# A change to a kernel

A Trainium2 kernel in raw Bass. Each change is traced through the code before it is run; then its result is given, and at the end why.

## The inputs

The reference program's inputs, by name, type and shape:

~~~text
x: float32 [16, 128, 128]
ctx_1024: float32 [16, 128, 128]
g_xattn: float32 [2]
g_ffn: float32 [2]
L0_xattn_w_q: float32 [128, 128]
L0_xattn_b_q: float32 [128]
L0_xattn_w_k: float32 [128, 128]
L0_xattn_b_k: float32 [128]
L0_xattn_w_v: float32 [128, 128]
L0_xattn_b_v: float32 [128]
L0_xattn_w_o: float32 [128, 128]
L0_xattn_b_o: float32 [128]
L0_ffn_gate_w: float32 [128, 64]
L0_ffn_shared_gate_w: float32 [128, 1]
L0_ffn_shared_gate_up_w: float32 [128, 512]
L0_ffn_shared_down_w: float32 [256, 128]
L0_ffn_expert_gate_up_w: float32 [64, 128, 128]
L0_ffn_expert_down_w: float32 [64, 64, 128]
L1_xattn_Wq: float32 [128, 128]
L1_xattn_bq: float32 [128]
L1_xattn_Wk: float32 [128, 128]
L1_xattn_bk: float32 [128]
L1_xattn_Wv: float32 [128, 128]
L1_xattn_bv: float32 [128]
L1_xattn_Wo: float32 [128, 128]
L1_xattn_bo: float32 [128]
L1_ffn_W: float32 [128, 128]
L1_ffn_b: float32 [128]
L1_ffn_V_r: float32 [128, 32]
L1_ffn_C: float32 [128, 32]
~~~

## The kernel

This version passes the check below. Parts that the changes do not touch are left out, as marked.

~~~python
from contextlib import ExitStack
import numpy as np
import concourse.bass as bass
from concourse import mybir
F32 = mybir.dt.float32
F16 = mybir.dt.float16
BF16 = mybir.dt.bfloat16
I32 = mybir.dt.int32
ALU = mybir.AluOpType
ACT = mybir.ActivationFunctionType
AXX = mybir.AxisListType.X
P = 128
NB = 16
D = 128
T = NB * P
HEADS, DH = 16, 8
G = 4
J = 4
SCALE = float(DH) ** -0.5
EXPERTS, TOPK, CAP = 64, 8, 64
# ... lines 21 to 23 left out
EG = 16
NG = EXPERTS // EG
DIG = 8
CH = NG * DIG
# ... lines 28 to 35 stand in the diff
    c[:, C_ID:C_ID + P] = np.eye(P)
# ... lines 37 to 50 stand in the diff
            return es.enter_context(nc.sbuf_tensor(name, shape, dt))
        def sem(name):
            return es.enter_context(nc.semaphore(name))
        bank = [es.enter_context(nc.psum_tensor(f"bank{i}", [P, 512], F32)) for i in range(8)]
        table = nc.dram_tensor("token_table", (T + 1, ROW), F32).ap()
# ... lines 56 to 75 stand in the diff
        negid_b = sb("negid_b", [P, P], BF16)
        tri_b = sb("tri_b", [P, P], BF16)
        ones_d = sb("ones_d", [P, G, 32])
        ident = CON[:, C_ID:C_ID + P]
# ... lines 80 to 87 stand in the diff
        KS = sb("KS", [P, 2, G, P], F16)
        VM = sb("VM", [P, 2, G, D])
        VM_p = VM[:, :, :, :].rearrange("p b g d -> p b (g d)")
        VM_blocks = [bass.AP(v.tensor, v.offset, [v.ap[0], [32, J], [D + DH, G], [1, DH]]) for v in (VM_p[:, 0, :], VM_p[:, 1, :])]
        NM = sb("NM", [P, G, J], BF16)
        E = STORE_B[:, :].rearrange("p (g n) -> p g n", g=G)
        RD = sb("RD", [P, D])
        CN = sb("CN", [P, 2, D])
        STATS = sb("STATS", [P, 2, 6])
        MV = sb("MV", [P, NB, 2])
        MV_now = sb("MV_now", [P, 2])
        RS3 = sb("RS3", [P, NB, 1])
        RS = RS3[:, :, 0]
        VE = sb("VE", [P, NB])
        NW = sb("NW", [P, 2, NB])
        TB = sb("TB", [P, NB, ROW])
        XNT = sb("XNT", [P, T])
        GW = sb("GW", [P, EXPERTS + 1])
        SGU = sb("SGU", [P, 2 * FS])
        SD = sb("SD", [P, 2, D])
        EGU = sb("EGU", [P, EXPERTS, 2 * FE])
        ED = sb("ED", [P, EXPERTS // 2, D])
        ROUTE = sb("ROUTE", [P, 4, NB, EXPERTS])
        LG = ROUTE[:, 0, :, :]
        LM = sb("LM", [P, NB, EXPERTS])
        MASK = sb("MASK", [P, NB, EXPERTS], BF16)
        POS = ROUTE[:, 1, :, :]
# ... lines 115 to 117 left out
        TOP = sb("TOP", [P, NB, 8])
        SUMS = sb("SUMS", [P, NB])
        SG = sb("SG", [P, NB])
        HOT = BIG[:, :].bitcast(F16).rearrange("p (w n e s) -> p w n e s", w=2, n=NB, s=DIG)
        GA = BIG[:, :].rearrange("p (c r) -> p c r", r=ROW)
# ... lines 123 to 135 left out
        HS = STORE_B[:, 1024:2048].rearrange("p (c n) -> p c n", c=2)
# ... lines 137 to 142 left out
        FVC = sb("FVC", [32, 2, D])
        zrow = sb("zrow", [1, ROW])
# ... lines 145 to 159 stand in the diff
        aggr_done, rs_step, rs_ready = sem("aggr_done"), sem("rs_step"), sem("rs_ready")
        zero_set, zero_st = sem("zero_set"), sem("zero_st")
        m_xn, m_tr, m_xt = sem("m_xn"), sem("m_tr"), sem("m_xt")
        m_lg, m_lgc, m_sub, m_exp, m_step, m_mask = (sem(n) for n in ("m_lg", "m_lgc", "m_sub", "m_exp", "m_step", "m_mask"))
        m_sg = sem("m_sg")
        m_pos, m_hot, m_ids, m_idx = sem("m_pos"), sem("m_hot"), sem("m_ids"), sem("m_idx")
        m_tab, m_tabw = sem("m_tab"), sem("m_tabw")
        g_in = [sem(f"g_in{g}") for g in range(NG)]
        g_tr, g_xt, g_up, g_tanh, g_h1, g_act, g_dn, g_yt, g_bk, g_ys, g_wd, g_own = (
            sem(n) for n in ("g_tr", "g_xt", "g_up", "g_tanh", "g_h1", "g_act", "g_dn", "g_yt", "g_bk", "g_ys", "g_wd", "g_own"))
        y_st = sem("y_st")
        h_mm, h_tanh, h_h1, h_act, h_dn, h_sh, h_x = (sem(n) for n in ("h_mm", "h_tanh", "h_h1", "h_act", "h_dn", "h_sh", "h_x"))
        p_in = [sem(f"p_in{i}") for i in range(4)]
        p_sum, p_x, p_st, p_mv = sem("p_sum"), sem("p_x"), sem("p_st"), sem("p_mv")
        f_w, f_wf, f_xn, f_tr, f_xt, f_mm, f_x = (sem(n) for n in ("f_w", "f_wf", "f_xn", "f_tr", "f_xt", "f_mm", "f_x"))
        f_st = [sem("f_st0"), sem("f_st1")]
        x_v = x.rearrange("(n p) d -> p n d", p=P)
        ctx_v = ctx.rearrange("(n p) d -> n p d", p=P)
# ... lines 178 to 180 left out
        def wait(eng, semaphore, value):
            if isinstance(value, int) and value <= 0:
                return
            eng.wait_ge(semaphore, value)
        def over_batches(eng, layer, step):
            def pair(i, last):
                for p in range(2):
                    step(i, p, NB * layer + 2 * i + p, last)
# ... lines 189 to 191 left out
            pair(NB // 2 - 1, True)
        block = es.enter_context(nc.Block())
# ... lines 194 to 200 stand in the diff
                b = i * 2 + p
                sp.dma_start(CXB[:, p, :], ctx_v[b, :, :]).then_inc(cx_in[p], 16)
            for p in range(2):
# ... lines 204 to 212 stand in the diff
            sp.dma_start(EGU[:, :, :], egu.rearrange("e h f -> h e f")).then_inc(ld_moe, 16)
            sp.dma_start(ED[:, :, :], edown.rearrange("(k u) i h -> (u i) k h", u=2)).then_inc(ld_moe, 16)
            sp.wait_ge(zero_set, 2)
            for n in range(4):
                sp.dma_start(parts_z[:, n * 4096:(n + 1) * 4096], ZERO).then_inc(zero_st, 16)
            sp.dma_start(table[0:1, :], zrow[:, :]).then_inc(zero_st, 16)
            with sp.Fori(1, NB // 2) as i:
                for p in range(2):
                    ctx_tile(i, p, i * 2 + p, False)
            sp.wait_ge(m_tab, 1)
            sp.dma_start(table[1:T + 1, :].rearrange("(n p) r -> p n r", p=P), TB[:, :, :]).then_inc(m_tabw, 16)
            for p in range(2):
                ctx_tile(0, p, NB + p, False)
            sp.wait_ge(y_st, 16 * CH)
            for n in range(NB):
                wait(sp, p_sum, n - 3)
                sp.dma_start(PART[:, n % 4, :], parts_v[n, :, :]).then_inc(p_in[n % 4], 16)
            with sp.Fori(1, NB // 2) as i:
                for p in range(2):
                    ctx_tile(i, p, i * 2 + (NB + p), False)
            for m in range(4):
                sp.wait_ge(f_x, m + 1)
                sp.dma_start(out_v[m], OT[:, m % 2, :, :]).then_inc(f_st[m % 2], 16)
            for s in f_st:
                sp.wait_ge(s, 32)
# ... lines 238 to 252 stand in the diff
            for g in range(NG):
                pool.wait_ge(m_idx, 1)
# ... lines 255 to 264 left out
                                            YS[:, c, :], None, bounds_check=T * TOPK - 1,
                                            oob_is_err=False).then_inc(y_st, 16)
# ... lines 267 to 308 stand in the diff
                                   start=True, stop=True)
                mm.then_inc(max_mm, 1)
            def scores(p, g, B):
                wait(pe, exp_done, B * 4 + (g - 1))
                t = bank[2 + g % 2]
                pe.matmul(t[:, :], KS[:, p, g, :], QM[:, p, g, :, :], start=True, stop=False)
                wait(pe, max_got, B * 4 + (g + 1))
                for j in range(J):
                    mm = pe.matmul(t[:, j * P:(j + 1) * P], NM[:, g, j:j + 1].to_broadcast([P, P]), negid_b[:, :],
                                   start=False, stop=(j == J - 1))
                mm.then_inc(score_mm, 1)
            def weighted(p, g, B):
                if g == 0:
                    wait(pe, ctx_done, B - 1)
                    wait(pe, v_done, B + 1)
                wait(pe, exp_done, B * 4 + (g + 1))
                acc = bank[5 + p]
                for j in range(J):
                    pe.matmul(acc[32 * j:32 * j + 32, 0:P], VM[:, p, g, 32 * j:32 * j + 32],
                              E[:, g, j * P:(j + 1) * P], start=(g == 0), stop=(g == G - 1), skip_group_check=True)
                for j in range(J):
                    mm = pe.matmul(acc[32 * j:32 * j + 32, P:2 * P], ones_d[:, g, :], E[:, g, j * P:(j + 1) * P],
                                   start=False, stop=(g == G - 1), skip_group_check=True)
                mm.then_inc(pv_mm, 1)
# ... lines 333 to 358 stand in the diff
                def step(i, p, B, last):
                    q = 1 - p
                    end = last and p == 1
                    first = isinstance(i, int) and i == 0 and p == 0
                    for g in range(G):
                        if g < 2:
                            max_pass(p, g + 2, B)
                        elif not end:
# ... lines 367 to 369 left out
                        elif not end:
                            scores(q, 0, B + 1)
                        if g > 0:
# ... lines 373 to 388 stand in the diff
                                o_project(layer, q, B - 1, x_done, B - 1)
                        if layer == 0 and first and g == 0:
                            pe.wait_ge(bias_set, 3)
                over_batches(pe, layer, step)
                weighted(1, G - 1, B0 + NB - 1)
                o_project(layer, 1, B0 + NB - 1, x_done, B0 + NB - 1)
            attention(0)
            for m in range(4):
                pe.wait_ge(m_xn, m + 1)
                pe.wait_ge(x_done, NB)
                for n in range(4):
                    mm = pe.transpose(bank[m][:, n * P:(n + 1) * P], TB[:, 4 * m + n, 0:D], ident)
                mm.then_inc(m_tr, 1)
            pe.wait_ge(ld_moe, 80)
            for m in range(4):
                pe.wait_ge(m_xt, m + 1)
                for n in range(4):
                    t = 4 * m + n
                    mm = pe.matmul(bank[4 + m][:, n * 65:(n + 1) * 65], XNT[:, t * P:(t + 1) * P], GW[:, :],
                                   start=True, stop=True)
                mm.then_inc(m_lg, 1)
# ... lines 410 to 418 left out
            def shared_down(m):
# ... lines 420 to 422 left out
                for n in range(4):
                    for c in range(2):
                        mm = pe.matmul(bank[4][:, n * P:(n + 1) * P], HS[:, c, n * P:(n + 1) * P], SD[:, c, :],
# ... lines 426 to 429 left out
            for h in range(2):
                pe.matmul(bank[6 + h][:, :], tri_b[:, :], MASK[:, 8 * h:8 * h + 8, :], start=True, stop=False)
                for t in range(8 * h + 7):
                    lo = max(8 * h, t + 1)
                    n = 8 * h + 8 - lo
                    mm = pe.matmul(bank[6 + h][:, (lo - 8 * h) * 64:512], ones_b[:, :],
# ... lines 436 to 438 left out
            for t in range(NB):
                pe.wait_ge(m_hot, t + 1)
                for g in range(NG):
                    mm = pe.matmul(bank[5][:, g * P:(g + 1) * P], HOT[:, 0, t, EG * g:EG * g + EG, :],
# ... lines 443 to 448 left out
            def expert_in(g):
                pe.wait_ge(g_in[g], 16 * DIG)
                for h in range(2):
# ... lines 452 to 455 left out
                    for s in range(4):
                        mm = pe.transpose(bank[h][:, s * P:(s + 1) * P], GA[:, g * DIG + 4 * h + s, 0:D], ident)
                    mm.then_inc(g_tr, 1)
            def expert_up(g):
# ... lines 460 to 462 left out
                for k in range(EG // 2):
                    for w in range(2):
                        for u in range(2):
                            e = 2 * k + u
                            mm = pe.matmul(bank[2 + w][64 * u:64 * u + 64, k * CAP:(k + 1) * CAP],
# ... lines 468 to 470 left out
            def expert_down(g):
# ... lines 472 to 477 left out
                for u in range(2):
                    o = bank[4 + u][:, :].rearrange("p (s k a) -> p s k a", s=DIG, k=EG // 2)
                    for k in range(EG // 2):
                        mm = pe.matmul(o[:, :, k, :], ED[64 * u:64 * u + 64, g * (EG // 2) + k, :],
# ... lines 482 to 484 left out
            def expert_back(g):
                pe.wait_ge(g_yt, g + 1)
                for h in range(2):
# ... lines 488 to 491 left out
                    for s in range(4):
                        mm = pe.transpose(bank[6 + h][:, s * P:(s + 1) * P],
                                          YT[:, 4 * h + s, :, :, :].rearrange("p k u a -> p (k u a)"), ident)
                    mm.then_inc(g_bk, 1)
# ... lines 496 to 503 left out
            for m in range(4):
# ... lines 505 to 507 left out
                pe.wait_ge(x_done, 2 * NB)
                for n in range(4):
                    mm = pe.transpose(bank[m % 2][:, n * P:(n + 1) * P], TB[:, 4 * m + n, 0:D], ident)
                mm.then_inc(f_tr, 1)
                pe.wait_ge(f_xt, m + 1)
                if m >= 2:
                    pe.wait_ge(f_x, m - 1)
                for n in range(4):
# ... lines 516 to 560 stand in the diff
                act.activation(E[:, g, :], bank[2 + g % 2][:, :], ACT.Exp, scale=SCALE).then_inc(exp_done, 1)
# ... lines 562 to 590 stand in the diff
                act.wait_ge(m_tr, m + 1)
                act.activation(XNT[:, m * 512:(m + 1) * 512], bank[m][:, :], ACT.Copy).then_inc(m_xt, 1)
            act.wait_ge(m_sub, 1)
            act.activation(LM[:, :, :], LM[:, :, :], ACT.Exp).then_inc(m_exp, 1)
            act.activation(SG[:, :], SG[:, :], ACT.Tanh, scale=0.5).then_inc(m_exp, 1)
            for m in range(4):
                for c in range(2):
# ... lines 598 to 600 left out
                    act.activation(TS_[:, c, :], bank[c][:, :], ACT.Tanh, scale=0.5).then_inc(h_tanh, 1)
            for g in range(NG):
                for h in range(2):
# ... lines 604 to 606 left out
                    act.activation(XG[:, g % 2, 4 * h:4 * h + 4, :], bank[h][:, :].rearrange("p (s n) -> p s n", s=4),
                                   ACT.Copy).then_inc(g_xt, 1)
# ... lines 609 to 611 left out
                act.activation(TG[:, :], bank[2][:, :], ACT.Tanh, scale=0.5).then_inc(g_tanh, 1)
# ... lines 613 to 615 left out
                for u in range(2):
                    act.activation(YT[:, :, :, u, :], bank[4 + u][:, :].rearrange("p (s k a) -> p s k a", s=DIG, a=DIG),
                                   ACT.Copy).then_inc(g_own, 1)
# ... lines 619 to 621 left out
            for m in range(4):
                act.wait_ge(f_tr, m + 1)
                act.activation(XNT[:, m * 512:(m + 1) * 512], bank[m % 2][:, :], ACT.Copy).then_inc(f_xt, 1)
        @block.vector
        def _(dve):
            steps_taken = [0]
            def rsqrt_of_variances(lo, hi):
                def link(ins):
                    steps_taken[0] += 1
                    ins.then_inc(rs_step, 1)
                    dve.wait_ge(rs_step, steps_taken[0])
                c = slice(lo, hi)
                link(dve.tensor_scalar(VE[:, c], MV[:, c, 1], EPS, None, ALU.add))
                link(dve.tensor_scalar(RS[:, c].bitcast(I32), VE[:, c].bitcast(I32), -0.5, RSQRT_SEED, ALU.mult, ALU.add))
                for n in range(3):
# ... lines 637 to 639 left out
                    ins = dve.scalar_tensor_tensor(out=RS[:, c], in0=NW[:, 1, c], scalar=1.5, in1=RS[:, c],
                                                   op0=ALU.add, op1=ALU.mult)
                    if n < 2:
                        link(ins)
                ins.then_inc(rs_ready, 1)
            def normalised(i, p, B):
                wait(dve, tr_mm, B - 1)
# ... lines 647 to 660 stand in the diff
                if n >= 2:
                    dve.wait_ge(mv_done, n - 1)
# ... lines 663 to 665 left out
                if n == 3:
# ... lines 667 to 669 left out
                    for p in range(2):
                        normalised(0, p, p)
# ... lines 672 to 677 stand in the diff
            def output_biases():
                dve.wait_ge(bias_mm, 1)
                dve.wait_ge(ld_b, 32)
                dve.tensor_tensor(WF[:, :], bank[6][:, 2 * D:3 * D], FWT[:, :], ALU.add).then_inc(bias_set, 1)
# ... lines 682 to 719 stand in the diff
                dve.reciprocal(RD[:, :], bank[5 + p][:, D:2 * D]).then_inc(recip_done, 1)
            def normalise_context(p, B):
                wait(dve, recip_done, B + 1)
                wait(dve, o_mm, B - 1)
                dve.tensor_tensor(CN[:, p, :], bank[5 + p][:, 0:D], RD[:, :], ALU.mult).then_inc(ctx_done, 1)
            def residual(layer, i, p, B):
                wait(dve, o_mm, B + 1)
                b = i * 2 + p
                dve.scalar_tensor_tensor(out=X[:, b, :], in0=bank[7][:, 0:D], scalar=TH[:, layer:layer + 1],
                                         in1=X[:, b, :], op0=ALU.mult, op1=ALU.add).then_inc(x_done, 1)
            def before_statistics(layer, B):
                wait(dve, x_done, B + 1)
                wait(dve, mv_done, B + (NB + NB * layer - 1))
            def before_mean_variance(layer, B):
                wait(dve, stat_done, B + (NB + NB * layer + 1))
                wait(dve, mv_done, B + (NB + NB * layer))
            def statistics(layer, i, p, B):
                dve.bn_stats(STATS[:, p, :], X[:, i * 2 + p, :]).then_inc(stat_done, 1)
            def mean_variance(layer, i, p, B):
                dve.bn_aggr(MV_now[:, :], STATS[:, p, :]).then_inc(aggr_done, 1)
            def keep_mean_variance(layer, i, p, B):
                wait(dve, aggr_done, B + 1)
                dve.tensor_copy(MV[:, i * 2 + p, :], MV_now[:, :]).then_inc(mv_done, 1)
            def attention(layer):
                B0 = NB * layer
# ... lines 745 to 801 stand in the diff
                dve.wait_ge(mv_done, NB * (2 * layer + 2))
            attention(0)
            rsqrt_of_variances(0, NB)
            dve.wait_ge(rs_ready, 3)
            for t in range(NB):
                ins = dve.tensor_scalar(TB[:, t, 0:D], X[:, t, :], MV[:, t, 0:1], RS[:, t:t + 1], ALU.subtract, ALU.mult)
                if t % 4 == 3:
                    ins.then_inc(m_xn, 1)
            step_n = [0]
            def link(ins):
                step_n[0] += 1
                ins.then_inc(m_step, 1)
# ... lines 814 to 820 left out
            for t in range(NB):
                ins = dve.max(TOP[:, t, :], LG[:, t, :])
            link(ins)
            for t in range(NB):
                ins = dve.match_replace(POS[:, t, :], TOP[:, t, :], LG[:, t, :], -3.0e38)
            dve.tensor_tensor(LM[:, :, :], LG[:, :, :], TOP[:, :, 0:1].to_broadcast([P, NB, EXPERTS]),
                              ALU.subtract).then_inc(m_sub, 1)
# ... lines 828 to 838 left out
            for h in range(2):
                ins = dve.tensor_copy(POS[:, 8 * h:8 * h + 8, :].rearrange("p n e -> p (n e)"), bank[6 + h][:, :])
# ... lines 841 to 918 left out
            for n in range(NB):
# ... lines 920 to 923 left out
                dve.scalar_tensor_tensor(out=X[:, n, :], in0=ysum[:, n % 2, :], scalar=TH[:, 2:3], in1=X[:, n, :],
                                         op0=ALU.mult, op1=ALU.add).then_inc(p_x, 1)
# ... lines 926 to 935 left out
            for t in range(NB):
                ins = dve.tensor_scalar(TB[:, t, 0:D], X[:, t, :], MV[:, t, 0:1], RS[:, t:t + 1], ALU.subtract, ALU.mult)
                if t % 4 == 3:
                    ins.then_inc(f_xn, 1)
            for m in range(4):
# ... lines 941 to 943 left out
                dve.scalar_tensor_tensor(out=OT[:, m % 2, :, :].rearrange("p n d -> p (n d)"), in0=bank[2 + m % 2][:, :],
                                         scalar=TH[:, 3:4], in1=X[:, 4 * m:4 * m + 4, :].rearrange("p n d -> p (n d)"),
                                         op0=ALU.mult, op1=ALU.add).then_inc(f_x, 1)
def kernel(x, ctx_1024, g_xattn, g_ffn, L0_xattn_w_q, L0_xattn_b_q, L0_xattn_w_k, L0_xattn_b_k, L0_xattn_w_v,
           L0_xattn_b_v, L0_xattn_w_o, L0_xattn_b_o, L0_ffn_gate_w, L0_ffn_shared_gate_w, L0_ffn_shared_gate_up_w,
           L0_ffn_shared_down_w, L0_ffn_expert_gate_up_w, L0_ffn_expert_down_w, L1_xattn_Wq, L1_xattn_bq,
           L1_xattn_Wk, L1_xattn_bk, L1_xattn_Wv, L1_xattn_bv, L1_xattn_Wo, L1_xattn_bo, L1_ffn_W, L1_ffn_b,
# ... lines 951 to 958 stand in the diff
              (a(L1_xattn_Wq).T, a(L1_xattn_Wk).T, a(L1_xattn_Wv).T, a(L1_xattn_Wo).T, a(L1_xattn_bq), a(L1_xattn_bk),
               a(L1_xattn_bv), a(L1_xattn_bo))]
    data = {
# ... lines 962 to 973 stand in the diff
        "sdown": a(L0_ffn_shared_down_w),
        "egu": a(L0_ffn_expert_gate_up_w),
        "edown": a(L0_ffn_expert_down_w),
# ... lines 977 to 982 left out
    for name, v in data.items():
        v = np.ascontiguousarray(v)
# ... lines 985 to 987 left out
    program(nc, out=out, **aps)
    r = run_bass_kernel_spmd(nc, [arrays], core_ids=[0])
    return r.results[0]["out_0"].reshape(NB, P, D)
~~~

## The check

Each version is built for the chip and then run in the instruction-level simulator with its race detector on. The run must end, and the outputs must be finite and agree with the reference within bounds. A version can fail by a data race, a semaphore race, a deadlock, NaN or inf, wrong values, a read of memory that it has not written, or a refusal by the build. The simulator fills memory that was never written with NaN and refuses most reads of bytes that still belong to an earlier tile.

## Change 1, to the kernel above

~~~diff
--- before.py
+++ after.py
@@ -28,8 +28,8 @@
 ROW = 256
 EPS = 1e-5
 RSQRT_SEED = float(0x5F3759DF)
-C_ID, C_TRI, C_QUAD, C_KLO, C_QLO, C_SPLIT, C_OWN, C_DIG, C_TOK, C_TOK8 = 0, 128, 256, 260, 261, 262, 265, 281, 289, 305
-NCONST = 321
+C_ID, C_TRI, C_QUAD, C_OWN, C_DIG, C_TOK, C_TOK8 = 0, 128, 256, 260, 276, 284, 300
+NCONST = 316
 def shape_constants():
     c = np.zeros((P, NCONST), np.float32)
     p = np.arange(P)
@@ -37,14 +37,12 @@
     c[:, C_TRI:C_TRI + P] = p[:, None] < p[None, :]
     for j in range(J):
         c[:, C_QUAD + j] = p // 32 == j
-    c[:, C_KLO] = (p % 32) // 8 >= 2
-    c[:, C_QLO] = (p // 8) % 2 == 1
     c[:, C_OWN:C_OWN + EG] = p[:, None] // DIG == np.arange(EG)[None, :]
     c[:, C_DIG:C_DIG + DIG] = np.arange(DIG)
     c[:, C_TOK:C_TOK + NB] = p[:, None] + P * np.arange(NB)[None, :] + 1
     c[:, C_TOK8:C_TOK8 + NB] = TOPK * (p[:, None] + P * np.arange(NB)[None, :])
     return c
-def program(nc, x, ctx, consts, wrep, wv, wo, brep, brow, bvcol, gates, gate_w, sgu, sdown, egu, edown,
+def program(nc, x, ctx, consts, wqkvo, bcol, brow, gates, gate_w, sgu, sdown, egu, edown,
             ffn_wt, ffn_vt, ffn_ct, out):
     with ExitStack() as es:
         def sb(name, shape, dt=F32):
@@ -56,20 +54,14 @@
         parts = nc.dram_tensor("expert_parts", (T * TOPK, D), F32).ap()
         X = sb("X", [P, NB, D])
         CON = sb("CON", [P, NCONST])
-        WREP = sb("WREP", [P, 2, 2, 512])
-        WV = sb("WV", [P, 2, D])
-        WO = sb("WO", [P, 2, D])
+        W = sb("W", [P, 2, 4, D])
+        BC = sb("BC", [P, 2, 3])
         NBO = 3 * D
-        NBR = 2 * 2 * 512 + NBO
         BIG = sb("BIG", [P, 8192])
         BR = BIG[:, 0:NBO]
         BR_rest = BIG[:, NBO:2 * NBO]
         BR_part = BIG[:, 2 * NBO:3 * NBO].bitcast(BF16).rearrange("p (k n) -> p k n", k=2)
-        BQK = sb("BQK", [P, 16])
-        BQ_rest = sb("BQ_rest", [P, 16])
-        BQ3 = sb("BQ3", [P, 3, 16], BF16)
-        B3 = sb("B3", [P, NBR], BF16)
-        BVC = sb("BVC", [P, 2])
+        B3 = sb("B3", [P, NBO], BF16)
         GT = sb("GT", [P, 4])
         TH = sb("TH", [P, 4])
         ones_b = sb("ones_b", [P, P], BF16)
@@ -80,8 +72,9 @@
         CXB = sb("CXB", [P, 2, D])
         XN = sb("XN", [P, 2, D])
         XC = sb("XC", [P, 2, 2 * D])
-        LO = sb("LO", [P, 2, 512], F16)
-        QS = sb("QS", [P, 1, 512], F16)
+        HL = sb("HL", [P, 2, 2, P], F16)
+        SEL = sb("SEL", [P, 2, 2, G, P], F16)
+        QS = sb("QS", [P, 512], F16)
         STORE_A = sb("STORE_A", [P, 2048])
         STORE_B = sb("STORE_B", [P, 2048])
         QM = STORE_A[:, :].bitcast(F16).rearrange("p (b g j q) -> p b g j q", b=2, g=G, j=J)
@@ -145,15 +138,15 @@
         OT = EGU[:, 0:8, :].rearrange("p (b n) d -> p b n d", b=2)
         ld_con, ld_w, ld_b, ld_moe, ld_ffn = (sem(n) for n in ("ld_con", "ld_w", "ld_b", "ld_moe", "ld_ffn"))
         ld_x = [sem(f"ld_x{m}") for m in range(4)]
-        ld_w0, ld_w1, ld_bqk, bqk_set, bqk_in = (sem(n) for n in ("ld_w0", "ld_w1", "ld_bqk", "bqk_set", "bqk_in"))
+        ld_w0, sel_zero, sel_set = sem("ld_w0"), sem("sel_zero"), sem("sel_set")
         cx_in = [sem("cx_in0"), sem("cx_in1")]
         const_set, dve_set, bias_mm, bias_set = sem("const_set"), sem("dve_set"), sem("bias_mm"), sem("bias_set")
         gates_done = sem("gates_done")
         max_mm, max_got, score_mm, exp_done, pv_mm = (sem(n) for n in ("max_mm", "max_got", "score_mm", "exp_done", "pv_mm"))
         xn_done, tr_mm, xc_done = sem("xn_done"), sem("tr_mm"), sem("xc_done")
-        q_mm, q_low, q_split = sem("q_mm"), sem("q_low"), sem("q_split")
-        q_masked, q_masked3 = sem("q_masked"), sem("q_masked3")
-        k_mm, k_low, k_split = sem("k_mm"), sem("k_low"), sem("k_split")
+        qk_mm, hi_done, split_done = sem("qk_mm"), sem("hi_done"), sem("split_done")
+        qs_mm, q_stacked, q_masked = sem("qs_mm"), sem("q_stacked"), sem("q_masked")
+        ks_mm, k_stacked = sem("ks_mm"), sem("k_stacked")
         v_mm, v_done = sem("v_mm"), sem("v_done")
         recip_done, ctx_done, o_mm, x_done, stat_done, mv_done = (
             sem(n) for n in ("recip_done", "ctx_done", "o_mm", "x_done", "stat_done", "mv_done"))
@@ -194,7 +187,6 @@
         @block.sync
         def _(sp):
             sp.dma_start(X[:, 0:4, :], x_v[:, 0:4, :]).then_inc(ld_x[0], 16)
-            sp.dma_start(BQK[:, :], brep.rearrange("(p c) -> p c", p=P)).then_inc(ld_bqk, 16)
             sp.dma_start(CON[:, :], consts).then_inc(ld_con, 16)
             def ctx_tile(i, p, B, last):
                 wait(sp, tr_mm, B - 1)
@@ -204,9 +196,9 @@
                 ctx_tile(0, p, p, False)
             for m in range(1, 4):
                 sp.dma_start(X[:, 4 * m:4 * m + 4, :], x_v[:, 4 * m:4 * m + 4, :]).then_inc(ld_x[m], 16)
-            sp.wait_ge(bqk_set, 2)
-            for k in range(3):
-                sp.dma_start(B3[32 * k:32 * k + 1, 0:2048], BQ3[:, k, :]).then_inc(bqk_in, 16)
+            sp.wait_ge(ld_w, 16)
+            sp.wait_ge(ld_ffn, 48)
+            sp.wait_ge(ld_b, 32)
             sp.dma_start(GW[:, :], gate_w).then_inc(ld_moe, 16)
             sp.dma_start(SGU[:, :], sgu).then_inc(ld_moe, 16)
             sp.dma_start(SD[:, :, :], sdown.rearrange("(c p) d -> p c d", p=P)).then_inc(ld_moe, 16)
@@ -238,15 +230,16 @@
         @block.gpsimd
         def _(pool):
             pool.memset(ones_b[:, :], 1.0).then_inc(const_set, 1)
-            pool.memset(B3[:, :], 0.0).then_inc(bqk_set, 1)
+            pool.memset(SEL[:, :, :, :, :], 0.0).then_inc(sel_zero, 1)
             pool.memset(ones_d[:, :, :], 0.0).then_inc(const_set, 1)
             pool.wait_ge(const_set, 2)
             for g in range(G):
                 pool.memset(ones_d[:, g, g * DH:(g + 1) * DH], 1.0).then_inc(const_set, 1)
             pool.memset(VM[:, :, :, :], 0.0).then_inc(const_set, 1)
+            pool.memset(B3[:, :], 0.0).then_inc(const_set, 1)
             pool.memset(zrow[:, :], float(T * TOPK)).then_inc(const_set, 1)
             pool.memset(ZERO, 0.0).then_inc(zero_set, 1)
-            pool.wait_ge(const_set, 8)
+            pool.wait_ge(const_set, 9)
             pool.memset(zrow[:, 0:D + EXPERTS], 0.0).then_inc(zero_set, 1)
             pool.wait_ge(zero_st, 80)
             pool.wait_ge(m_tabw, 16)
@@ -267,42 +260,45 @@
         @block.tensor
         def _(pe):
             def output_biases():
-                pe.wait_ge(ld_w, 48)
+                pe.wait_ge(ld_w, 16)
                 pe.wait_ge(ld_ffn, 48)
                 for layer in range(2):
-                    pe.matmul(bank[6][:, layer * D:(layer + 1) * D], BVC[:, layer:layer + 1].to_broadcast([P, P]),
-                              WO[:, layer, :], start=True, stop=True)
+                    pe.matmul(bank[6][:, layer * D:(layer + 1) * D], BC[:, layer, 2:3].to_broadcast([P, P]),
+                              W[:, layer, 3, :], start=True, stop=True)
                 pe.matmul(bank[6][:, 2 * D:3 * D], FVC[:, 0, :], FVC[:, 1, :], start=True, stop=True).then_inc(bias_mm, 1)
             def transposes(layer, i, p, B):
                 wait(pe, xn_done, B + 1)
                 pe.wait_ge(cx_in[p], i * 16 + (NB // 2 * layer + 1) * 16)
-                wait(pe, v_done, B)
+                wait(pe, split_done, B)
+                wait(pe, x_done, B - 3)
                 pe.transpose(bank[7][:, 0:D], XN[:, p, :], ident)
                 pe.transpose(bank[7][:, D:2 * D], CXB[:, p, :], ident).then_inc(tr_mm, 1)
-            def project(layer, which, moving, last_out):
+            def v_project(layer, p, B, read, value):
+                wait(pe, read, value)
+                pe.matmul(bank[7][:, 0:D], XC[:, p, D:2 * D], W[:, layer, 2, :], start=True, stop=True).then_inc(v_mm, 1)
+            def qk_project(layer, p, B):
+                wait(pe, xc_done, B + 1)
+                for which in range(2):
+                    mm = pe.matmul(bank[7][:, (1 + which) * D:(2 + which) * D], W[:, layer, which, :],
+                                   XC[:, p, which * D:(which + 1) * D], start=True, stop=True)
+                mm.then_inc(qk_mm, 1)
+            def stack(which, done):
                 for g in range(G):
-                    pe.matmul(bank[4][:, g * P:(g + 1) * P], WREP[:, layer, which, g * P:(g + 1) * P], moving,
-                              start=True, stop=False)
-                    off = (layer * 2 + which) * 512 + g * P
-                    mm = pe.matmul(bank[4][:, g * P:(g + 1) * P], B3[:, off:off + P], ones_b[:, :],
-                                   start=False, stop=True)
-                mm.then_inc(last_out, 1)
-            def q_project(layer, p, B):
-                wait(pe, xc_done, B + 1)
-                wait(pe, k_split, B)
-                project(layer, 0, XC[:, p, 0:D], q_mm)
-            def k_project(layer, p, B):
-                wait(pe, q_split, B + 1)
-                project(layer, 1, XC[:, p, D:2 * D], k_mm)
-            def v_project(layer, p, B):
-                wait(pe, xc_done, B + 1)
-                wait(pe, x_done, B - 2)
-                pe.matmul(bank[7][:, 0:D], XC[:, p, D:2 * D], WV[:, layer, :], start=True, stop=True).then_inc(v_mm, 1)
+                    for part in range(2):
+                        mm = pe.matmul(bank[4][:, g * P:(g + 1) * P], SEL[:, which, part, g, :], HL[:, which, part, :],
+                                       start=(part == 0), stop=(part == 1))
+                mm.then_inc(done, 1)
+            def q_stack(B):
+                wait(pe, split_done, B + 1)
+                wait(pe, k_stacked, B)
+                stack(0, qs_mm)
+            def k_stack(B):
+                wait(pe, q_stacked, B + 1)
+                stack(1, ks_mm)
             def max_pass(p, g, B):
                 if g == 0:
                     wait(pe, q_masked, B + 1)
-                    wait(pe, q_masked3, B + 1)
-                    wait(pe, k_split, B + 1)
+                    wait(pe, k_stacked, B + 1)
                 wait(pe, max_got, B * 4 + (g - 1))
                 for j in range(J):
                     mm = pe.matmul(bank[g % 2][:, j * P:(j + 1) * P], QM[:, p, g, j, :], KS[:, p, g, :],
@@ -333,26 +329,29 @@
             def o_project(layer, p, B, read, value):
                 wait(pe, ctx_done, B + 1)
                 wait(pe, read, value)
-                off = 2048 + layer * D
-                pe.matmul(bank[7][:, 0:D], CN[:, p, :], WO[:, layer, :], start=True, stop=False)
+                off = layer * D
+                pe.matmul(bank[7][:, 0:D], CN[:, p, :], W[:, layer, 3, :], start=True, stop=False)
                 pe.matmul(bank[7][:, 0:D], ones_b[:, :], B3[:, off:off + D], start=False, stop=True).then_inc(o_mm, 1)
             def attention(layer):
                 B0 = NB * layer
                 pe.wait_ge(ld_con, 16)
                 transposes(layer, 0, 0, B0)
                 if layer == 0:
-                    pe.wait_ge(ld_w0, 16)
-                    pe.wait_ge(bqk_in, 48)
-                    pe.wait_ge(const_set, 8)
+                    pe.wait_ge(ld_w0, 32)
                 else:
-                    pe.wait_ge(ld_w1, 16)
-                q_project(layer, 0, B0)
-                k_project(layer, 0, B0)
+                    pe.wait_ge(ld_w, 16)
+                v_project(layer, 0, B0, xc_done, B0 + 1)
+                qk_project(layer, 0, B0)
+                transposes(layer, 0, 1, B0 + 1)
                 if layer == 0:
+                    pe.wait_ge(sel_set, 1)
+                q_stack(B0)
+                k_stack(B0)
+                qk_project(layer, 1, B0 + 1)
+                if layer == 0:
+                    pe.wait_ge(const_set, 9)
                     output_biases()
-                v_project(layer, 0, B0)
-                transposes(layer, 0, 1, B0 + 1)
-                q_project(layer, 1, B0 + 1)
+                q_stack(B0 + 1)
                 max_pass(0, 0, B0)
                 max_pass(0, 1, B0)
                 scores(0, 0, B0)
@@ -373,16 +372,22 @@
                             weighted(p, g - 1, B)
                         elif not first:
                             weighted(q, G - 1, B - 1)
+                        if g == 0 and not last:
+                            transposes(layer, i + 1, p, B + 2)
                         if g == 0 and not end:
-                            k_project(layer, q, B + 1)
-                            v_project(layer, q, B + 1)
+                            k_stack(B + 1)
+                        if g == 1 and not end:
+                            if last:
+                                v_project(layer, q, B + 1, x_done, B - 1)
+                            else:
+                                v_project(layer, q, B + 1, xc_done, B + 3)
                         if g == 1 and not last:
-                            transposes(layer, i + 1, p, B + 2)
-                        if g == 2 and not last:
-                            q_project(layer, p, B + 2)
+                            qk_project(layer, p, B + 2)
+                        if g == 3 and not last:
+                            q_stack(B + 2)
                         if g == 3 and not first:
                             if not last:
-                                o_project(layer, q, B - 1, xc_done, B + 3)
+                                o_project(layer, q, B - 1, split_done, B + 3)
                             elif p == 0:
                                 o_project(layer, q, B - 1, v_done, B + 2)
                             else:
@@ -516,45 +521,45 @@
                     t = 4 * m + n
                     pe.matmul(bank[2 + m % 2][:, n * P:(n + 1) * P], XNT[:, t * P:(t + 1) * P], WF[:, :],
                               start=True, stop=False)
-                    mm = pe.matmul(bank[2 + m % 2][:, n * P:(n + 1) * P], ones_b[:, :], B3[:, 2048 + 2 * D:NBR],
+                    mm = pe.matmul(bank[2 + m % 2][:, n * P:(n + 1) * P], ones_b[:, :], B3[:, 2 * D:NBO],
                                    start=False, stop=True)
                 mm.then_inc(f_mm, 1)
         @block.scalar
         def _(act):
-            act.dma_start(WREP[:, 0, :, :], wrep[:, 0, :, :]).then_inc(ld_w0, 16)
-            act.dma_start(WV[:, :, :], wv).then_inc(ld_w, 16)
-            act.dma_start(WO[:, :, :], wo).then_inc(ld_w, 16)
-            act.dma_start(BVC[:, :], bvcol).then_inc(ld_w, 16)
+            act.dma_start(W[:, 0, :, :], wqkvo[:, 0, :, :]).then_inc(ld_w0, 16)
+            act.dma_start(BC[:, :, :], bcol).then_inc(ld_w0, 16)
+            act.dma_start(W[:, 1, :, :], wqkvo[:, 1, :, :]).then_inc(ld_w, 16)
             act.dma_start(GT[:, :], gates.rearrange("(a n) -> a n", a=1).to_broadcast([P, 4])).then_inc(ld_b, 16)
             act.dma_start(BR[:, :], brow.rearrange("(a n) -> a n", a=1).to_broadcast([P, NBO])).then_inc(ld_b, 16)
             act.dma_start(FWT[:, :], ffn_wt).then_inc(ld_ffn, 16)
             act.dma_start(FVC[:, 0, :], ffn_vt).then_inc(ld_ffn, 16)
             act.dma_start(FVC[:, 1, :], ffn_ct).then_inc(ld_ffn, 16)
-            act.dma_start(WREP[:, 1, :, :], wrep[:, 1, :, :]).then_inc(ld_w1, 16)
             act.wait_ge(ld_b, 32)
             act.activation(TH[:, :], GT[:, :], ACT.Tanh).then_inc(gates_done, 1)
             def transposed(p, B):
                 wait(act, tr_mm, B + 1)
                 wait(act, v_mm, B - 1)
                 act.activation(XC[:, p, :], bank[7][:, 0:2 * D], ACT.Copy).then_inc(xc_done, 1)
-            def q_low_part(B):
-                wait(act, q_mm, B + 1)
-                wait(act, q_split, B)
-                act.activation(LO[:, 0, :], bank[4][:, :], ACT.Copy, scale=CON[:, C_QLO:C_QLO + 1]).then_inc(q_low, 1)
-            def k_low_part(B):
-                wait(act, k_mm, B + 1)
-                wait(act, k_split, B)
-                act.activation(LO[:, 1, :], bank[4][:, :], ACT.Copy, scale=CON[:, C_KLO:C_KLO + 1]).then_inc(k_low, 1)
-            def q_mask3(p, B):
-                wait(act, q_split, B + 1)
-                wait(act, score_mm, B * 4 - 4)
-                act.activation(QM[:, p, :, J - 1, :], QS[:, 0, :].rearrange("p (g q) -> p g q", g=G), ACT.Copy,
-                               scale=CON[:, C_QUAD + J - 1:C_QUAD + J]).then_inc(q_masked3, 1)
             def values(p, B):
                 wait(act, v_mm, B + 1)
                 wait(act, pv_mm, B * 4 - 4)
                 act.activation(VM_blocks[p], bank[7][:, 0:D].rearrange("p (j g d) -> p j g d", j=J, g=G),
                                ACT.Copy).then_inc(v_done, 1)
+            def high_parts(layer, B):
+                wait(act, qk_mm, B + 1)
+                wait(act, ks_mm, B)
+                act.activation(HL[:, 0, 0, :], bank[7][:, D:2 * D], ACT.Identity, bias=BC[:, layer, 0:1])
+                act.activation(HL[:, 1, 0, :], bank[7][:, 2 * D:3 * D], ACT.Identity,
+                               bias=BC[:, layer, 1:2]).then_inc(hi_done, 1)
+            def q_stack_out(B):
+                wait(act, qs_mm, B + 1)
+                wait(act, q_masked, B)
+                act.activation(QS[:, :], bank[4][:, :], ACT.Copy).then_inc(q_stacked, 1)
+            def k_stack_out(p, B):
+                wait(act, ks_mm, B + 1)
+                wait(act, score_mm, B * 4 - 4)
+                act.activation(KS[:, p, :, :].rearrange("p g k -> p (g k)"), bank[4][:, :],
+                               ACT.Copy).then_inc(k_stacked, 1)
             def exponentials(g, B):
                 wait(act, score_mm, B * 4 + (g + 1))
                 wait(act, pv_mm, B * 4 + (g - 3))
@@ -562,29 +567,31 @@
             def attention(layer):
                 B0 = NB * layer
                 transposed(0, B0)
-                q_low_part(B0)
-                k_low_part(B0)
-                q_mask3(0, B0)
                 values(0, B0)
+                high_parts(layer, B0)
                 transposed(1, B0 + 1)
-                q_low_part(B0 + 1)
+                q_stack_out(B0)
+                k_stack_out(0, B0)
+                high_parts(layer, B0 + 1)
                 exponentials(0, B0)
                 def step(i, p, B, last):
                     end = last and p == 1
                     q = 1 - p
                     for g in range(G):
+                        if g == 0 and not end:
+                            q_stack_out(B + 1)
                         if g < 3:
                             exponentials(g + 1, B)
                         elif not end:
                             exponentials(0, B + 1)
+                        if g == 0 and not last:
+                            transposed(p, B + 2)
                         if g == 0 and not end:
-                            q_mask3(q, B + 1)
-                            k_low_part(B + 1)
+                            k_stack_out(q, B + 1)
+                        if g == 1 and not end:
                             values(q, B + 1)
                         if g == 1 and not last:
-                            transposed(p, B + 2)
-                        if g == 2 and not last:
-                            q_low_part(B + 2)
+                            high_parts(layer, B + 2)
                 over_batches(act, layer, step)
             attention(0)
             for m in range(4):
@@ -647,14 +654,6 @@
                 b = i * 2 + p
                 dve.tensor_scalar(XN[:, p, :], X[:, b, :], MV[:, b, 0:1], RS3[:, b, :],
                                   ALU.subtract, ALU.mult).then_inc(xn_done, 1)
-            dve.wait_ge(ld_bqk, 16)
-            dve.tensor_copy(BQ3[:, 0, :], BQK[:, :]).then_inc(dve_set, 1)
-            dve.wait_ge(dve_set, 1)
-            dve.tensor_tensor(BQ_rest[:, :], BQK[:, :], BQ3[:, 0, :], ALU.subtract).then_inc(dve_set, 1)
-            dve.wait_ge(dve_set, 2)
-            dve.tensor_copy(BQ3[:, 1, :], BQ_rest[:, :]).then_inc(dve_set, 1)
-            dve.wait_ge(dve_set, 3)
-            dve.tensor_tensor(BQ3[:, 2, :], BQ_rest[:, :], BQ3[:, 1, :], ALU.subtract).then_inc(bqk_set, 1)
             for n in range(NB):
                 if n % 4 == 0:
                     dve.wait_ge(ld_x[n // 4], 16)
@@ -672,6 +671,15 @@
                     dve.wait_ge(ld_con, 16)
                     dve.tensor_scalar(negid_b[:, :], ident, -1.0, None, ALU.mult).then_inc(dve_set, 1)
                     dve.tensor_copy(tri_b[:, :], CON[:, C_TRI:C_TRI + P]).then_inc(dve_set, 1)
+                    dve.wait_ge(sel_zero, 1)
+                    rows = ident.rearrange("p (j g d) -> p j g d", j=J, g=G)
+                    for g in range(G):
+                        for part in range(2):
+                            for t in range(2):
+                                for which, term in ((0, 2 * t + part), (1, 2 * part + t)):
+                                    out_rows = SEL[:, which, part, g, :].rearrange("p (j t d) -> p j t d", j=J, t=4)
+                                    ins = dve.tensor_copy(out_rows[:, :, term, :], rows[:, :, g, :])
+                    ins.then_inc(sel_set, 1)
             dve.wait_ge(mv_done, NB)
             rsqrt_of_variances(4, NB)
             dve.wait_ge(rs_ready, 2)
@@ -682,38 +690,36 @@
                 dve.tensor_tensor(BR[:, 0:2 * D], bank[6][:, 0:2 * D], BR[:, 0:2 * D], ALU.add).then_inc(bias_set, 1)
                 dve.wait_ge(bias_set, 2)
                 dve.tensor_copy(BR_part[:, 0, :], BR[:, :]).then_inc(dve_set, 1)
+                dve.wait_ge(dve_set, 3)
+                dve.tensor_tensor(BR_rest[:, :], BR[:, :], BR_part[:, 0, :], ALU.subtract).then_inc(dve_set, 1)
+                dve.wait_ge(dve_set, 4)
+                dve.tensor_copy(BR_part[:, 1, :], BR_rest[:, :]).then_inc(dve_set, 1)
+                dve.wait_ge(dve_set, 5)
+                dve.tensor_tensor(BR[:, :], BR_rest[:, :], BR_part[:, 1, :], ALU.subtract).then_inc(dve_set, 1)
                 dve.wait_ge(dve_set, 6)
-                dve.tensor_tensor(BR_rest[:, :], BR[:, :], BR_part[:, 0, :], ALU.subtract).then_inc(dve_set, 1)
-                dve.wait_ge(dve_set, 7)
-                dve.tensor_copy(BR_part[:, 1, :], BR_rest[:, :]).then_inc(dve_set, 1)
-                dve.wait_ge(dve_set, 8)
-                dve.tensor_tensor(BR[:, :], BR_rest[:, :], BR_part[:, 1, :], ALU.subtract).then_inc(dve_set, 1)
-                dve.wait_ge(dve_set, 9)
-                dve.tensor_copy(B3[0:1, 2048:NBR], BR_part[0:1, 0, :])
-                dve.tensor_copy(B3[32:33, 2048:NBR], BR_part[32:33, 1, :])
-                dve.tensor_copy(B3[64:65, 2048:NBR], BR[64:65, :]).then_inc(bias_set, 1)
+                dve.wait_ge(const_set, 9)
+                dve.tensor_copy(B3[0:1, 0:NBO], BR_part[0:1, 0, :])
+                dve.tensor_copy(B3[32:33, 0:NBO], BR_part[32:33, 1, :])
+                dve.tensor_copy(B3[64:65, 0:NBO], BR[64:65, :]).then_inc(bias_set, 1)
             def maxima(g, B):
                 wait(dve, max_mm, B * 4 + (g + 1))
                 wait(dve, score_mm, B * 4 + (g - 3))
                 dve.tensor_reduce(NM[:, g, :], bank[g % 2][:, :].rearrange("p (j k) -> p j k", j=J), AXX,
                                   ALU.max).then_inc(max_got, 1)
-            def q_parts(B):
-                wait(dve, q_low, B + 1)
-                wait(dve, q_masked, B)
-                wait(dve, q_masked3, B)
-                dve.tensor_tensor(QS[:, 0, :], bank[4][:, :], LO[:, 0, :], ALU.subtract).then_inc(q_split, 1)
+            def low_parts(layer, B):
+                wait(dve, hi_done, B + 1)
+                for which in range(2):
+                    ins = dve.scalar_tensor_tensor(out=HL[:, which, 1, :], in0=bank[7][:, (1 + which) * D:(2 + which) * D],
+                                                   scalar=BC[:, layer, which:which + 1], in1=HL[:, which, 0, :],
+                                                   op0=ALU.add, op1=ALU.subtract)
+                ins.then_inc(split_done, 1)
             def q_mask(p, B):
-                wait(dve, q_split, B + 1)
+                wait(dve, q_stacked, B + 1)
                 wait(dve, score_mm, B * 4 - 4)
-                for j in range(J - 1):
-                    ins = dve.tensor_scalar(QM[:, p, :, j, :], QS[:, 0, :].rearrange("p (g q) -> p g q", g=G),
+                for j in range(J):
+                    ins = dve.tensor_scalar(QM[:, p, :, j, :], QS[:, :].rearrange("p (g q) -> p g q", g=G),
                                             CON[:, C_QUAD + j:C_QUAD + j + 1], None, ALU.mult)
                 ins.then_inc(q_masked, 1)
-            def k_parts(p, B):
-                wait(dve, k_low, B + 1)
-                wait(dve, score_mm, B * 4 - 4)
-                dve.tensor_tensor(KS[:, p, :, :].rearrange("p g k -> p (g k)"), bank[4][:, :], LO[:, 1, :],
-                                  ALU.subtract).then_inc(k_split, 1)
             def reciprocals(p, B):
                 wait(dve, pv_mm, B * 4 + 4)
                 wait(dve, ctx_done, B)
@@ -745,57 +751,55 @@
                 if layer > 0:
                     for p in range(2):
                         normalised(0, p, B0 + p)
-                q_parts(B0)
+                low_parts(layer, B0)
                 q_mask(0, B0)
-                k_parts(0, B0)
+                low_parts(layer, B0 + 1)
                 if layer == 0:
                     output_biases()
                 maxima(0, B0)
                 maxima(1, B0)
-                q_parts(B0 + 1)
                 def step(i, p, B, last):
                     q = 1 - p
                     end = last and p == 1
                     first = isinstance(i, int) and i == 0
                     one_back = i - 1 if p == 0 else i
+                    alone = first and p == 0
                     for g in range(G):
-                        if g == 0 and not first:
-                            residual(layer, i - 1, p, B - 2)
+                        if g == 0 and not last:
+                            normalised(i + 1, p, B + 2)
+                        if g == 3 and not alone:
+                            residual(layer, one_back, q, B - 1)
+                            before_statistics(layer, B - 1)
                         if g == 1 and not first:
-                            before_statistics(layer, B - 2)
+                            before_mean_variance(layer, B - 2)
                         if g < 2:
                             maxima(g + 2, B)
                         elif not end:
                             maxima(g - 2, B + 1)
                         if g == 0 and not end:
                             q_mask(q, B + 1)
-                        if g == 1:
-                            if not first:
-                                statistics(layer, i - 1, p, B - 2)
-                            if not end:
-                                k_parts(q, B + 1)
-                        if g == 2 and not (first and p == 0):
-                            if not first:
-                                before_mean_variance(layer, B - 2)
+                        if g == 1 and not first:
+                            mean_variance(layer, i - 1, p, B - 2)
+                        if g == 1 and not alone:
                             reciprocals(q, B - 1)
-                            if not first:
-                                mean_variance(layer, i - 1, p, B - 2)
+                        if g == 1 and not first:
+                            keep_mean_variance(layer, i - 1, p, B - 2)
+                        if g == 1 and not alone:
                             normalise_context(q, B - 1)
-                            if not first:
-                                keep_mean_variance(layer, i - 1, p, B - 2)
-                        if g == 0 and not last:
-                            normalised(i + 1, p, B + 2)
-                        if g == 3 and not last:
-                            q_parts(B + 2)
+                        if g == 2 and not last:
+                            low_parts(layer, B + 2)
+                        if g == 3 and not alone:
+                            statistics(layer, one_back, q, B - 1)
                 over_batches(dve, layer, step)
                 n = NB // 2 - 1
                 B1 = B0 + NB - 1
                 reciprocals(1, B1)
                 normalise_context(1, B1)
                 for p in range(2):
-                    residual(layer, n, p, B1 - 1 + p)
-                    before_statistics(layer, B1 - 1 + p)
-                    statistics(layer, n, p, B1 - 1 + p)
+                    if p == 1:
+                        residual(layer, n, p, B1 - 1 + p)
+                        before_statistics(layer, B1 - 1 + p)
+                        statistics(layer, n, p, B1 - 1 + p)
                     before_mean_variance(layer, B1 - 1 + p)
                     mean_variance(layer, n, p, B1 - 1 + p)
                     keep_mean_variance(layer, n, p, B1 - 1 + p)
@@ -951,8 +955,6 @@
            L1_ffn_V_r, L1_ffn_C):
     import concourse.bacc as bacc
     from concourse.bass_utils import run_bass_kernel_spmd
-    g, j, t, d = np.meshgrid(np.arange(G), np.arange(J), np.arange(4), np.arange(DH), indexing="ij")
-    cols = ((J * j + g) * DH + d + 0 * t).reshape(-1)
     a = np.asarray
     layers = [(a(L0_xattn_w_q), a(L0_xattn_w_k), a(L0_xattn_w_v), a(L0_xattn_w_o), a(L0_xattn_b_q), a(L0_xattn_b_k),
                a(L0_xattn_b_v), a(L0_xattn_b_o)),
@@ -962,12 +964,9 @@
         "x": a(x).reshape(T, D),
         "ctx": a(ctx_1024).reshape(T, D),
         "consts": shape_constants(),
-        "wrep": np.stack([np.stack([w[0][:, cols], w[1][:, cols]], 1) for w in layers], 1),
-        "wv": np.stack([w[2] for w in layers], 1),
-        "wo": np.stack([w[3] for w in layers], 1),
-        "brep": np.concatenate([w[k][cols] for w in layers for k in (4, 5)]),
+        "wqkvo": np.stack([np.stack(w[0:4], 1) for w in layers], 1),
+        "bcol": np.stack([np.stack(w[4:7], 1) for w in layers], 1),
         "brow": np.concatenate([layers[0][7], layers[1][7], a(L1_ffn_b)]),
-        "bvcol": np.stack([w[6] for w in layers], 1),
         "gates": np.concatenate([a(g_xattn), a(g_ffn)]),
         "gate_w": np.concatenate([a(L0_ffn_gate_w), a(L0_ffn_shared_gate_w)], 1),
         "sgu": a(L0_ffn_shared_gate_up_w),
~~~

### Trace

1. The hunks in order.
 - Constants: C_KLO, C_QLO and C_SPLIT go; NCONST becomes 316.
 - Buffers: WREP, WV, WO become W; BVC becomes BC; B3 shrinks to 384 columns; LO becomes HL and SEL; QS is 2-D.
 - Semaphores: the q/k low and split sets become qk_mm, hi_done, split_done, qs_mm, q_stacked, ks_mm, k_stacked, sel_zero and sel_set.
 - Sync queue: the bias DMAs go; waits on ld_w, ld_ffn and ld_b come in.
 - Pool: SEL is zeroed second; B3's memset now increments const_set, total 9.
 - PE: Q and K are projected once into bank 7 columns D:3D, then stacked through SEL into bank 4. The prologue and the step order change, and `const_set` moves.
 - ACT: `high_parts`, `q_stack_out`, `k_stack_out`.
 - DVE: SEL fill, `low_parts`, four quadrant masks, residual and statistics moved.
 - Host: inputs repacked.

2. Columns: 0, 128, 256 (+4), 260 (+16), 276 (+8), 284 (+16), 300 (+16) give 316. SBUF shrinks: WREP alone was 8 KiB per partition and W is 4 KiB; SEL is 4 KiB, while B3 loses 4 KiB and LO 2 KiB. Space is not an issue.

3. SEL arithmetic. Q uses term 2t+part: high in terms 0 and 2, low in 1 and 3. K uses 2*part+t: high in 0 and 1, low in 2 and 3. Contraction over the four terms gives hh, lh, hl and ll, the full product. Source rows j,g,d map to destination columns j,term,d for each g, which matches the old `cols`. The biases enter through ACT Identity and are added again in `low_parts` before the high part is subtracted. Values hold up.

4. Operands: `low_parts` has one PSUM tensor (bank 7), one SBUF tensor and a pointer scalar, which is legal. BC is loaded under ld_w0, whose two DMAs give 32; PE waits `ld_w0, 32` before qk_mm, so ACT and, through hi_done, DVE read it after loading. For layer 1 PE waits ld_w 16, one DMA.

5. const_set: ones_b, ones_d, four slices, VM, B3, zrow make 9, matching `pool.wait_ge(const_set, 9)`. Does DVE's write to B3 follow the memset? `dve.wait_ge(const_set, 9)` precedes its three copies. Closed.

6. Removed block: PE used to execute `pe.wait_ge(const_set, 8)` before `q_project(layer, 0, B0)`, so it stood before every v_project. What did it order? Pool runs `pool.memset(VM[:, :, :, :], 0.0)`, and ACT's `values` writes `VM_blocks[p]` in the same tensor. Formerly values(0,0) waited v_mm 1, raised by a PE instruction behind that wait. Now PE runs transposes, `wait_ge(ld_w0, 32)`, then `v_project(layer, 0, B0, xc_done, B0 + 1)`. The new `const_set, 9` stands after `qk_project(layer, 1, B0 + 1)`, far behind it.

7. Does another chain cover VM? values(0,0) waits v_mm 1; `pv_mm` at -4 is skipped. v_mm 1 needs xc_done 1, from transposed(0) on tr_mm 1. tr_mm 1 needs xn_done 1, cx_in[0] 16 and ld_con; x_done and split_done waits are zero or less. xn_done comes from normalised(0) in the n==3 branch, above the printed `dve.wait_ge(sel_zero, 1)`. Even sel_zero covers Pool's memsets only up to the second, while VM's is after ones_d and its four slices. ACT's printed waits are on ld_b, tr_mm and v_mm, none from Pool. Lines 667 to 669 are left out and are not assumed to add one. So Pool's write of VM[:, 0] and ACT's first write of it are unordered. A late memset would also erase batch 0's values.

8. PE reads VM in `weighted` after const_set 9 in its own stream, so the read is ordered with the memset; only the two writers are not. The second batch's `values(q, 1)` waits xc_done 3, which rests on tr_mm 3 after `const_set, 9` on PE. Only B=0 is exposed.

9. Bank 7 in the prologue: v_project writes columns 0:D and raises v_mm; next PE runs `qk_project`, whose wait `xc_done, B + 1` is already met, and writes D:3D of the same bank. ACT's values(0,0) starts on v_mm 1 and reads bank 7 0:D. Does anything separate them? `values` does not wait qk_mm and `qk_project` does not wait v_done. PE write and ACT read share bank and quadrants; the Trainium skill's PSUM page says disjoint columns of one bank × quadrant still collide.

10. Middle trip, B=4, g==1: v_project(5) waits xc_done 7, then qk_project(6) waits xc_done 7, already met. values(5) waits v_mm 6. The same overlap is allowed on every trip that is not last. The other bank 7 edges hold: o_project(3) waits split_done 7, behind values(5) and high_parts(6) in ACT's stream; transposes(7) waits split_done 7 and x_done 4, the residual of batch 3.

11. Last trips: B=14 does v_project(15) on x_done 13, residual 12 done; no qk_project follows. o_project(13) waits v_done 16. The final layer-0 residual comes in the epilogue; transposes(16) needs xn_done 17, behind it on DVE.

12. Deadlock, B=0: PE transposes(1) waits split_done 1, given by low_parts(0) on hi_done 1, from qk_mm 1, already issued. k_stack(0) waits q_stacked 1. qk(1) needs xc_done 2, placed before q_stack_out(0) in ACT. q_stack(1) waits split_done 2 and k_stacked 1: both precede. DVE's output_biases waits bias_mm, issued by PE before q_stack(1) and after qk(1). Middle: k_stack(B+1) waits q_stacked B+2, placed at g==0 on ACT ahead of exponentials(1). residual(B-1) at DVE g==3 waits o_mm B, which PE issues at g==3 after needing split_done B+3, raised at DVE g==2. No cycle.

13. HL reuse: high_parts(B) waits ks_mm B, so both stacks of B-1 have read it. Bank 4 alternates by q_stacked and k_stacked. STATS: before_statistics(B-1) waits mv_done B+14; step B's g==1 has already given B+15. Closed.

14. Ranking: the VM double write (steps 6, 7) is unordered in layer 0's first batch, and the bank 7 overlap (step 9) follows at once and recurs. Both are missing orders. Numbers may come out right if Pool finishes early, but a race detector should object first. The remaining doubt is whether the detector goes by order or by actual overlap in time. The expected failure is a data race.

Verdict before the run: it fails with a data race (chance of passing: 13 in 100).

### Result

The version failed with a data race.

~~~text
PsumBankConflict: PSUM bank conflict (core 0): Activation READ(bank7) and the earlier PE WRITE(bank7) both use PSUM bank 7, partitions 0-31, and nothing orders them: the earlier instruction is PE instruction #5 and engine Activation is only synchronized with PE instructions through #3.
Prior Instruction I-432 :  PE Matmult out=[dt.float32@bank7_set+256:[[512, 128], [1, 128]]] in=[dt.float32@XC_set+128:[[512, 128], [1, 128]], dt.float32@W_set+128:[[1024, 128], [1, 128]]] start_tensor_calc=True stop_tensor_calc=True tile_size=(128, 128) tile_position=(0, 0)  update:S[qk_mm]++1
Current Instruction I-2598 : ACT Activation wait:S[v_mm]>=1 out=[dt.float32@VM_set:[[1024, 128], [32, 4], [136, 4], [1, 8]]] in=[dt.float32@bank7_set:[[512, 128], [1, 128]], 0, 1, 0] func=ActivationFunctionType.Copy  update:S[v_done]++1
~~~

## Trying a fix

Step 9 found it: I-432 is `qk_project(layer, 0, B0)`, raising `qk_mm`; I-2598 is `values(0, B0)`, waiting only `v_mm`. Bank 7 needs `v_done` before each `qk_project`, recurring as step 10 says. Step 6's VM writers need ACT to wait `const_set`.

~~~diff
--- before.py
+++ after.py
@@ -278,4 +278,5 @@
                 pe.matmul(bank[7][:, 0:D], XC[:, p, D:2 * D], W[:, layer, 2, :], start=True, stop=True).then_inc(v_mm, 1)
             def qk_project(layer, p, B):
+                wait(pe, v_done, B)
                 wait(pe, xc_done, B + 1)
                 for which in range(2):
@@ -342,4 +343,5 @@
                     pe.wait_ge(ld_w, 16)
                 v_project(layer, 0, B0, xc_done, B0 + 1)
+                pe.wait_ge(v_done, B0 + 1)
                 qk_project(layer, 0, B0)
                 transposes(layer, 0, 1, B0 + 1)
@@ -568,4 +570,6 @@
                 B0 = NB * layer
                 transposed(0, B0)
+                if layer == 0:
+                    act.wait_ge(const_set, 9)
                 values(0, B0)
                 high_parts(layer, B0)
~~~

In a step, `qk_project` of batch B+2 now waits `v_done` B+2, hence `values(q, B + 1)`; the prologue waits B0+1. ACT reaches those values before `high_parts`, and their `pv_mm` count is issued earlier on PE, so no cycle appears. Pool reaches `const_set` 9 without waiting on ACT or PE, so the VM wait ends too. The risk left is a second fault hidden behind the first, in the moved residuals or left-out lines. Chance of passing: 83 in 100.

The patched version passed the check.

The run confirms that no bank 7 conflict or other fault remains for the check; the patched version was not run on a chip. The patch cures the fault. It gives up the overlap of `qk_project` with ACT's `values`, which was the hazard itself. `const_set` 9 also covers B3 and zrow, more than VM needs; no run tested that wait alone. By the printed lines, issuing `qk_project` ahead of `v_project` in both places would also order the two, because `values` would then wait for a `v_mm` raised behind both writes.

## Why change 1 failed

The rule is that two engines may not use one bank and quadrant without an order between them, whatever the columns. It stands in the message and in the Trainium skill's PSUM page. Before the change Q and K went to bank 4, and the next bank 7 write after V, in `transposes` or, in the last pair, in `o_project`, waited for `v_done`. That page measured TensorE writes against ScalarE reads: error 1004 and mostly wrong data for the reader. On a chip an overlap would do harm; this kernel was not run there.

The trace in hindsight. Step 9 decided it, and step 10 named its repetition. Step 8 says "`values(q, 1)` waits xc_done 3"; `values` waits `v_mm` 2, and it is `v_project` for batch 1 that waits `xc_done` 3, so its conclusion stands. Step 14 put the VM double write ahead of bank 7; the report named bank 7. The VM order of steps 6 and 7 is missing in the printed lines, with lines 667 to 669 left out; no run shows it reported. The patched version supplies that order on ACT before `values(0, B0)`. Its pass agrees with step 12's finding of no cycle, since the patch only adds waits.

To carry over. When projections that used separate PSUM banks are packed into one, check that any two accesses by different engines to one bank and quadrant are ordered, even at disjoint columns. A TensorE write must either finish before the semaphore that releases the ScalarE or VectorE access is raised, or wait for that access.
